# A change to a kernel

A Trainium2 kernel in Tile for eight cores. Each change is traced through the code before it is run; then its result is given, and at the end why.

## The inputs

From the reference program:

~~~python
kernel_name = 'mk_seq_preln_d2_jaxref_r8_fc35a2'
~~~

The reference program's inputs, by name, type and shape, before any split over the cores:

~~~text
L0_attn_x: bfloat16 [16, 256, 256]
L0_attn_wq: bfloat16 [256, 256]
L0_attn_wk: bfloat16 [256, 256]
L0_attn_wv: bfloat16 [256, 256]
L0_attn_wo: bfloat16 [256, 256]
L0_ffn_w_gate_up: bfloat16 [2048, 256]
L0_ffn_w_down: bfloat16 [256, 1024]
L1_attn_Wq: bfloat16 [256, 256]
L1_attn_bq: bfloat16 [256]
L1_attn_Wk: bfloat16 [256, 64]
L1_attn_bk: bfloat16 [64]
L1_attn_Wv: bfloat16 [256, 64]
L1_attn_bv: bfloat16 [64]
L1_attn_Wo: bfloat16 [64, 256]
L1_attn_bo: bfloat16 [256]
L1_ffn_Wg: bfloat16 [8, 256]
L1_ffn_W1: bfloat16 [8, 176, 256]
L1_ffn_W2: bfloat16 [8, 176, 256]
L1_ffn_W3: bfloat16 [8, 256, 176]
~~~

## The kernel

This version passes the check below.

~~~python
from contextlib import nullcontext
import numpy as np
import ml_dtypes
from concourse import bass, mybir
F32 = mybir.dt.float32
BF16 = mybir.dt.bfloat16
ALU = mybir.AluOpType
ACTF = mybir.ActivationFunctionType
AX = mybir.AxisListType
LAG = 1
LO, HI = 1e-30, 1e30
WARM = 13
FILL = (12, 0)
SPLIT = 5
HEAD = 3
TANH = set()
KDT = F32
def input_shard_spec():
    return {"L0_attn_x": (("core_a", "core_b", "hbm"), None, None)}
def _consts():
    ident = np.eye(128)
    r = np.arange(128)
    dup = ((r[:, None] // 32 == r[None, :] // 32) & (r[:, None] % 16 == r[None, :] % 16)).astype(np.float64)
    inv = 1.0 / 10000.0 ** (np.arange(8) * 2.0 / 16)
    ang = np.arange(256)[None, :] * inv[r % 8][:, None]
    rr = (r % 32)[:, None]
    cs = np.where(rr < 16, np.cos(ang), np.where(rr < 24, -np.sin(ang), np.sin(ang)))
    mneg = np.where(r[None, :] <= r[:, None], 0.0, -30000.0)
    c1 = np.concatenate([ident, dup, cs, mneg], axis=1)
    sel8 = np.zeros((8, 128))
    for i in range(128):
        sel8[i // 16, i] = 0.5
    ones = np.ones((8, 256))
    c2 = np.concatenate([sel8, ones], axis=1)
    return c1.astype(ml_dtypes.bfloat16), c2.astype(ml_dtypes.bfloat16)
def kernel(tc, ins, outs):
    nc = tc.nc
    out = outs[0]
    c1_np, c2_np = _consts()
    c1_d = nc.inline_tensor(c1_np, name="kc1")
    c2_d = nc.inline_tensor(c2_np, name="kc2")
    V, S, G, T = nc.vector, nc.scalar, nc.gpsimd, nc.tensor
    with tc.sbuf_pool(name="w", bufs=1) as wp, tc.sbuf_pool(name="a", bufs=5) as ap, \
            tc.sbuf_pool(name="h", bufs=2) as hp, \
            tc.psum_pool(name="pa", bufs=2) as pa_, tc.psum_pool(name="pc", bufs=1) as pc:
        kept = {}
        def keep_(shape, dt, name):
            if name not in kept:
                kept[name] = wp.tile(shape, dt, name=name)
            return kept[name]
        def wt_(s, shape, dt=F32):
            return pc.tile(shape, dt, name=f"w{s}")
        def st_(s, shape, dt=F32):
            return pa_.tile(shape, dt, name=f"s{s}")
        def acc_(s, shape):
            return pc.tile(shape, F32, name=f"acc{s}")
        xin = [keep_([128, 2, 256], BF16, name=f"xin{s}") for s in range(2)]
        def load(name, shape, src, eng):
            t = keep_(shape, BF16, name=name)
            eng.dma_start(out=t[:], in_=src)
            return t
        def load_w(key, cols, eng):
            return load("w_" + key, [128, 2, cols], ins[key].rearrange("(k p) c -> p k c", p=128), eng)
        xsrc = lambda s: ins["L0_attn_x"][s].rearrange("(t p) d -> p t d", p=128)
        nc.sync.dma_start(out=xin[0][:], in_=xsrc(0))
        wq = load_w("L0_attn_wq", 256, nc.scalar)
        nc.sync.dma_start(out=xin[1][:], in_=xsrc(1))
        wk = load_w("L0_attn_wk", 256, nc.scalar)
        wv = load_w("L0_attn_wv", 256, nc.sync)
        c1 = load("c1", [128, 640], c1_d[:, :], nc.scalar)
        wo = load_w("L0_attn_wo", 256, nc.sync)
        ident = c1[:, 0:128]
        dup = c1[:, 128:256]
        cs = c1[:, 256:512]
        mneg = c1[:, 512:640]
        wz = keep_([128, 512], BF16, name="wz")
        V.memset(wz[:], 0.0)
        wd = keep_([128, 1], F32, name="wd")
        S.activation(out=wd[:], in_=wz[:, 0:1], func=ACTF.Exp)
        pz = acc_(1, [128, 512])
        for _ in range(WARM):
            T.matmul(pz[:], wz[:, 0:128], wz[:], start=True, stop=True)
        nhalf = keep_([128, 2], F32, name="nhalf")
        G.memset(nhalf[:], -0.5)
        vaug = []
        for s in range(2):
            a = keep_([128, 2, 16, 17], BF16, name=f"va0_{s}")
            G.memset(a[:, :, :, 16:17], 1.0)
            b = keep_([128, 2, 4, 17], BF16, name=f"va1_{s}")
            G.memset(b[:, :, :, 16:17], 1.0)
            vaug.append((a, b))
        ones = keep_([128, 128], BF16, name="ones")
        G.memset(ones[:], 1.0)
        nms = []
        for s in range(2):
            nms.append([])
            for i in range(2):
                t = keep_([128, 2, 128], BF16, name=f"nm{s}{i}")
                G.memset(t[:], 0.0)
                nms[s].append(t)
        def pad_l0(w, name):
            t = keep_([128, 2, 4, 128], BF16, name=name)
            tv = t[:].rearrange("p k g (j r) -> p (k g j) r", r=32)
            nv = w[:].rearrange("p k (h i) -> p (k h) i", i=16)
            V.tensor_copy(out=tv[:, :, 0:16], in_=nv)
            V.tensor_copy(out=tv[:, :, 16:24], in_=nv[:, :, 8:16])
            V.tensor_copy(out=tv[:, :, 24:32], in_=nv[:, :, 0:8])
            return t
        W = {}
        def prep0():
            W["q0"] = pad_l0(wq, "wqp")
            W["k0"] = pad_l0(wk, "wkp")
        def prep_ffn():
            W["c2"] = load("c2", [8, 384], c2_d[:, :], nc.sync)
            W["guT"] = keep_([128, 2, 2048], BF16, name="wguT")
            nc.sync.dma_start_transpose(out=W["guT"][:], in_=ins["L0_ffn_w_gate_up"][:, :])
            W["dT"] = keep_([128, 8, 256], BF16, name="wdT")
            nc.sync.dma_start_transpose(out=W["dT"][:], in_=ins["L0_ffn_w_down"][:, :])
        def prep_l1_loads():
            W["l1q"] = load_w("L1_attn_Wq", 256, nc.sync)
            W["l1k"] = load_w("L1_attn_Wk", 64, nc.sync)
            W["l1v"] = load_w("L1_attn_Wv", 64, nc.sync)
            W["l1o"] = load("l1o", [64, 256], ins["L1_attn_Wo"][:, :], nc.sync)
            bias = keep_([1, 640], BF16, name="bias")
            for key, lo, n in (("bq", 0, 256), ("bk", 256, 64), ("bo", 384, 256)):
                nc.sync.dma_start(out=bias[0:1, lo:lo + n], in_=ins["L1_attn_" + key][None, :])
            W["bias"] = bias
            W["bvc"] = load("bvc", [64, 1], ins["L1_attn_bv"][:, None], nc.sync)
            W["wg8"] = load("wg8", [8, 256], ins["L1_ffn_Wg"][:, :], nc.sync)
        def prep_moe_loads():
            w3n = keep_([128, 2, 8, 176], BF16, name="w3n")
            for k in range(2):
                nc.sync.dma_start(out=w3n[:, k], in_=ins["L1_ffn_W3"][:, k * 128:(k + 1) * 128, :].rearrange("e d h -> d e h"))
            W["w3n"] = w3n
            for i in (1, 2):
                W[f"w{i}T"] = keep_([128, 2, 1408], BF16, name=f"w{i}T")
                nc.sync.dma_start_transpose(out=W[f"w{i}T"][:], in_=ins[f"L1_ffn_W{i}"].rearrange("e h d -> (e h) d"))
        def prep_moe():
            w3p = keep_([128, 2, 11, 8, 16], BF16, name="w3p")
            W["w3T"] = keep_([128, 11, 256], BF16, name="w3T")
            for k in range(2):
                for e in range(0, 8, 2):
                    G.tensor_copy(out=w3p[:, k, :, e:e + 2].rearrange("p c e q -> p e c q"),
                                  in_=W["w3n"][:, k, e:e + 2].rearrange("p e (q c) -> p e c q", q=16))
                    if e % 4:
                        yield 0.5
                nc.sync.dma_start_transpose(out=W["w3T"][:, :, k * 128:(k + 1) * 128], in_=w3p[:, k].rearrange("p c e q -> p (c e q)"))
            W["wgT"] = keep_([128, 2, 8], BF16, name="wgT")
            pg = wt_(1, [128, 2, 256], BF16)
            for k in range(2):
                T.transpose(pg[:, k, 0:8], W["wg8"][:, k * 128:(k + 1) * 128], ident[0:8, 0:8])
            V.tensor_copy(out=W["wgT"][:], in_=pg[:, :, 0:8])
            pw = wt_(1, [128, 8])
            for k in range(2):
                T.matmul(pw[:], ones[:], W["wgT"][:, k, :], start=(k == 0), stop=(k == 1))
            W["wsum"] = keep_([128, 8], F32, name="wsum")
            V.tensor_copy(out=W["wsum"][:], in_=pw[:])
        def make_idf():
            W["idf"] = keep_([128, 128], F32, name="idf")
            with tc.issue_after(W["pow"].ins):
                G.tensor_copy(out=W["idf"][:], in_=ident)
        def pad_l1(src, dst, f=1.0):
            sv = src.rearrange("p h (i a) -> p h a i", a=2)
            d0 = dst[:, :, 0:16].rearrange("p h (a i) -> p h a i", a=2)
            for o, i in ((d0, sv), (dst[:, :, 16:24], sv[:, :, 1, :]), (dst[:, :, 24:32], sv[:, :, 0, :])):
                if f == 1.0:
                    G.tensor_copy(out=o, in_=i)
                else:
                    G.tensor_scalar_mul(o, i, f)
        def gsum(src, n, P, name):
            v = src.rearrange("p h (g d) -> p h g d", g=4)
            a = keep_([P, n, 16], F32, name=name + "a")
            b = keep_([P, n, 16], F32, name=name + "b")
            G.tensor_add(out=a[:], in0=v[:, :, 0, :], in1=v[:, :, 1, :])
            G.tensor_add(out=b[:], in0=v[:, :, 2, :], in1=v[:, :, 3, :])
            G.tensor_add(out=a[:], in0=a[:], in1=b[:])
            return a
        def prep_l1():
            l1qs = gsum(W["l1q"][:].rearrange("p k (h c) -> p (k h) c", c=64), 8, 128, "l1qs")
            W["q1"] = keep_([128, 2, 128], BF16, name="l1qp")
            pad_l1(l1qs[:], W["q1"][:].rearrange("p k (h r) -> p (k h) r", r=32), 0.25)
            yield 1
            W["k1"] = keep_([128, 2, 128], BF16, name="l1kp")
            pad_l1(W["l1k"][:].rearrange("p k (h c) -> p (k h) c", c=16), W["k1"][:].rearrange("p k (h r) -> p (k h) r", r=32))
            yield 1
            bias = W["bias"]
            bqs = gsum(bias[0:1, 0:256].rearrange("p (h c) -> p h c", c=64), 4, 1, "bqs")
            W["bq"] = keep_([1, 128], BF16, name="bqp")
            pad_l1(bqs[:], W["bq"][:].rearrange("p (h r) -> p h r", r=32), 0.25)
            yield 1
            W["bk"] = keep_([1, 128], BF16, name="bkp")
            pad_l1(bias[0:1, 256:320].rearrange("p (h c) -> p h c", c=16), W["bk"][:].rearrange("p (h r) -> p h r", r=32))
            yield 1
            one = W["c2"][0:1, 128:384]
            pb = wt_(1, [128, 2])
            T.matmul(pb[:, 0:1], W["bq"][0:1, :], one[:, 0:1], start=True, stop=True)
            T.matmul(pb[:, 1:2], W["bk"][0:1, :], one[:, 0:1], start=True, stop=True)
            W["bcol"] = keep_([128, 2], F32, name="bcol")
            V.tensor_copy(out=W["bcol"][:], in_=pb[:])
            bvr = keep_([64, 128], BF16, name="bvr")
            G.tensor_copy(out=bvr[:], in_=W["bvc"][:].to_broadcast([64, 128]))
            pcv = wt_(1, [128, 256])
            T.matmul(pcv[:], bvr[:], W["l1o"][:], start=True, stop=False)
            T.matmul(pcv[:], one[:, 0:128], bias[0:1, 384:640], start=False, stop=True)
            W["cvec"] = keep_([128, 256], F32, name="cvec")
            V.tensor_copy(out=W["cvec"][:], in_=pcv[:])
        wo_mm = {}
        def fill(s, n, after):
            if n:
                pz = acc_(s, [128, 512])
                with tc.issue_after(after.ins):
                    for _ in range(n):
                        T.matmul(pz[:, 0:256], wz[:, 0:128], wz[:, 0:256], start=True, stop=True)
        def resid_stats(res, parts, x, stats, keep=None):
            lst = [ap.tile([128, 6], F32, name=f"lnst{t}") for t in range(2)]
            lve = [ap.tile([128, 1], F32, name=f"lnve{t}") for t in range(2)]
            lmv = keep[0:2] if keep else [ap.tile([128, 2], F32, name=f"lnmv{t}") for t in range(2)]
            lrs = keep[2:4] if keep else [ap.tile([128, 1], F32, name=f"lnrs{t}") for t in range(2)]
            for t in range(2):
                if parts is not None:
                    V.tensor_add(out=res[:, t, :], in0=parts[t], in1=x[:, t, :])
                V.bn_stats(out=lst[t][:], in_=res[:, t, :])
            for t in range(2):
                V.bn_aggr(out=lmv[t][:], in_=lst[t][:])
                V.tensor_scalar_add(lve[t][:], lmv[t][:, 1:2], 1e-5)
                W["pow"] = G.tensor_tensor(out=lrs[t][:], in0=lve[t][:], in1=nhalf[:, 0:1], op=ALU.pow)
            stats[:] = list(zip(lmv, lrs))
        def transp(s, src, name):
            ps = wt_(s, [128, 2, 256], BF16)
            for t in range(2):
                for k in range(2):
                    T.transpose(ps[:, k, t * 128:(t + 1) * 128], src[:, t, k * 128:(k + 1) * 128], ident)
            dst = ap.tile([128, 2, 256], BF16, name=name, bufs=2)
            S.copy(out=dst[:], in_=ps[:])
            return dst
        def layernorm_T(s, x, st, xnT=None):
            xn = ap.tile([128, 2, 256], BF16, name="xn")
            ps = wt_(s, [128, 2, 256], BF16)
            xnT = ap.tile([128, 2, 256], BF16, name="xnT") if xnT is None else xnT
            for t in range(2):
                mv, rs = st[t]
                V.tensor_scalar(xn[:, t, :], x[:, t, :], mv[:, 0:1], rs[:, 0:1], ALU.subtract, ALU.mult)
                for k in range(2):
                    T.transpose(ps[:, k, t * 128:(t + 1) * 128], xn[:, t, k * 128:(k + 1) * 128], ident)
                S.copy(out=xnT[:, :, t * 128:(t + 1) * 128], in_=ps[:, :, t * 128:(t + 1) * 128])
            return xnT
        BLK = ((0, 0, 0), (128, 128, 0), (256, 128, 128))
        acts, count = {}, {}
        def preload(func, key=None):
            if key is not None:
                count[key] = count.get(key, 0) + 1
                if count[key] % 2:
                    return
            d = ap.tile([128, 1], F32, name="wd2")
            with tc.issue_after(acts[0].ins), tc.issue_after(acts[1].ins):
                S.activation(out=d[:], in_=wz[:, 0:1], func=func)
        def heads1(s, st, va, at):
            qk, kd, _ = st
            po = acc_(s, [128, 2, 4, 17])
            ps, pt = {}, {}
            def score(h):
                r0 = h * 32
                p = ps[h] = st_(s, [128, 384])
                for lo, n, q0 in ((0, 128, 0), (128, 256, 128)):
                    T.matmul(p[:, lo:lo + n], qk[r0:r0 + 32, 0, q0:q0 + 128], kd[r0:r0 + 32, 0:n],
                             start=(lo == 0), stop=False, skip_group_check=True)
                for lo in (0, 256):
                    T.matmul(p[:, lo:lo + 128], ident, mneg, start=False, stop=True, skip_group_check=True)
            def soft(h):
                p = ps[h]
                nm = [ap.tile([128, 1], F32, name=f"nm{s}{t}") for t in range(2)]
                e = pt[h] = ap.tile([128, 384], BF16, name=f"pt{s}")
                for t, lo, n in ((0, 0, 128), (1, 128, 256)):
                    V.tensor_reduce(out=nm[t][:], in_=p[:, lo:lo + n], axis=AX.X, op=ALU.max, negate=True)
                for t, lo, n in ((0, 0, 128), (1, 128, 256)):
                    acts[s] = S.activation(out=e[:, lo:lo + n], in_=p[:, lo:lo + n], func=ACTF.Exp, bias=nm[t][:])
            def value(h):
                pp = wt_(s, [128, 384], BF16)
                for lo in (0, 128, 256):
                    T.transpose(pp[:, lo:lo + 128], pt[h][:, lo:lo + 128], ident)
                e = ap.tile([128, 384], BF16, name=f"ptT{s}")
                if h in (1, 3):
                    V.tensor_copy(out=e[:], in_=pp[:])
                else:
                    S.copy(out=e[:], in_=pp[:])
                T.matmul(po[:, 0, h, :], e[:, 0:128], va[:, 0, h, :], start=True, stop=True)
                T.matmul(po[:, 1, h, :], e[:, 128:256], va[:, 0, h, :], start=True, stop=False)
                T.matmul(po[:, 1, h, :], e[:, 256:384], va[:, 1, h, :], start=False, stop=True)
            score(0)
            yield 0.5
            score(1)
            for h in range(4):
                soft(h)
                yield 0.5
                if h + 2 < 4:
                    score(h + 2)
                value(h)
                yield 0.5
            preload(ACTF.Silu, "a1")
            rec = ap.tile([128, 2, 4], F32, name="rec1")
            V.reciprocal(rec[:], po[:, :, :, 16])
            V.tensor_mul(out=at[:, :, 0:64].rearrange("p t (h c) -> p t h c", c=16), in0=po[:, :, :, 0:16],
                         in1=rec[:, :, :, None].to_broadcast([128, 2, 4, 16]))
        def attention(x, s, l1, res, ln, use_max=True):
            nh = 4 if l1 else 16
            ng = nh // 4
            va = vaug[s][1 if l1 else 0]
            xnT = layernorm_T(s, x, ln)
            yield 4
            st = {}
            def front_a(g):
                pqk = wt_(s, [128, 2, 256])
                for i, w in enumerate((W["q1"], W["k1"]) if l1 else (W["q0"], W["k0"])):
                    for k in range(2):
                        lw = w[:, k, :] if l1 else w[:, k, g, :]
                        T.matmul(pqk[:, i, :], lw, xnT[:, k, :], start=(k == 0), stop=(k == 1))
                qk = ap.tile([128, 2, 256], BF16, name=f"qk{s}")
                if l1:
                    for i in (1, 0):
                        V.scalar_tensor_tensor(qk[:, i, :], pqk[:, i, :], W["bcol"][:, i:i + 1], cs, ALU.add, ALU.mult)
                else:
                    W["rope", s, g] = V.tensor_mul(out=qk[:], in0=pqk[:], in1=cs[:, None, :].to_broadcast([128, 2, 256]))
                st[g] = [qk, None, None]
            def front_b(g):
                pkd = wt_(s, [128, 256], KDT)
                T.matmul(pkd[:], dup, st[g][0][:, 1, :], start=True, stop=True)
                kd = ap.tile([128, 256], BF16, name=f"kd{s}")
                V.tensor_copy(out=kd[:], in_=pkd[:])
                st[g][1] = kd
            def rowmax(g):
                qk, kd, _ = st[g]
                nm = nms[s][g % 2]
                for j in range(4):
                    r0 = j * 32
                    pm = st_(s, [128, 384])
                    for lo, q0, k0 in BLK:
                        T.matmul(pm[:, lo:lo + 128], qk[r0:r0 + 32, 0, q0:q0 + 128], kd[r0:r0 + 32, k0:k0 + 128],
                                 start=(lo == 0), stop=(lo == 128), skip_group_check=True)
                    for lo in (0, 256):
                        T.matmul(pm[:, lo:lo + 128], ident, mneg, start=False, stop=True, skip_group_check=True)
                    V.tensor_reduce(out=nm[:, 0, r0:r0 + 1], in_=pm[:, 0:128], axis=AX.X, op=ALU.max, negate=True)
                    V.tensor_reduce(out=nm[:, 1, r0:r0 + 1], in_=pm[:, 128:384], axis=AX.X, op=ALU.max, negate=True)
                    yield 0.6
                pnm = wt_(s, [128, 256], BF16)
                for t in range(2):
                    T.transpose(pnm[:, t * 128:(t + 1) * 128], nm[:, t, :], ident)
                nmT = ap.tile([128, 256], BF16, name=f"nmT{s}")
                V.tensor_copy(out=nmT[:], in_=pnm[:])
                st[g][2] = nmT
            at = ap.tile([128, 2, 256], BF16, name="at", bufs=2)
            def scores(g, j):
                qk, kd, nmT = st[g]
                ps = []
                for jj in (j, j + 1):
                    ps.append(st_(s, [128, 384]))
                for lo, n, kc in ((0, 256, 0), (256, 128, 1)):
                    q0 = 256 - n
                    for i in range(2):
                        r0 = (j + i) * 32
                        T.matmul(ps[i][:, lo:lo + n], kd[r0:r0 + 32, kc * 128:(kc + 1) * 128], qk[r0:r0 + 32, 0, q0:256],
                                 start=(lo == 0), stop=not use_max, skip_group_check=True)
                    if use_max:
                        for i in range(2):
                            r0 = (j + i) * 32
                            T.matmul(ps[i][:, lo:lo + n], ones[r0:r0 + 32, :], nmT[r0:r0 + 32, q0:256], start=False, stop=True, skip_group_check=True)
                pts = []
                for i in range(2):
                    pt = ap.tile([128, 384], BF16, name=f"pt{s}")
                    acts[s] = S.activation(out=pt[:], in_=ps[i][:], func=ACTF.Exp, scale=0.25)
                    dv = pt[:].rearrange("p (c q) -> p c q", q=128)[:, 0:3:2, :]
                    G.affine_select(out=dv, in_=dv, pattern=[[0, 2], [1, 128]], compare_op=ALU.is_ge, fill=0.0, base=0, channel_multiplier=-1)
                    pts.append(pt)
                st[g, j] = pts
            def values(g, j):
                for i in range(2):
                    h = g * 4 + j + i
                    pt = st[g, j][i]
                    if h % 8 == 0:
                        st["po"] = acc_(s, [128, 2, 8, 17])
                    po = st["po"]
                    T.matmul(po[:, 0, h % 8, :], pt[:, 0:128], va[:, 0, h, :], start=True, stop=True)
                    T.matmul(po[:, 1, h % 8, :], pt[:, 128:256], va[:, 0, h, :], start=True, stop=False)
                    T.matmul(po[:, 1, h % 8, :], pt[:, 256:384], va[:, 1, h, :], start=False, stop=True)
                if h % 8 == 7 or h == nh - 1:
                    norm(h // 8)
            def norm(hb):
                n = min(8, nh)
                po = st["po"]
                rec = recs[s][:, hb] if not l1 else ap.tile([128, 2, 8], F32, name="rec")
                V.reciprocal(rec[:, :, 0:n], po[:, :, 0:n, 16])
                V.tensor_mul(out=at[:, :, hb * 128:hb * 128 + n * 16].rearrange("p t (h c) -> p t h c", c=16), in0=po[:, :, 0:n, 0:16],
                             in1=rec[:, :, 0:n, None].to_broadcast([128, 2, n, 16]))
            front_a(0)
            yield 1
            front_b(0)
            pv = wt_(s, [128, 2, 256])
            for t in range(2):
                o = pv[:, t, 0:nh * 16]
                for k in range(2):
                    T.matmul(o, xnT[:, k, t * 128:(t + 1) * 128], (W["l1v"] if l1 else wv)[:, k, :], start=(k == 0), stop=(k == 1))
            S.copy(out=va[:, :, :, 0:16], in_=pv[:, :, 0:nh * 16].rearrange("p t (h c) -> p t h c", c=16))
            yield 1
            if l1:
                yield from heads1(s, st[0], va, at)
            prev = None
            for g in range(0 if l1 else ng):
                if use_max:
                    yield from rowmax(g)
                for j in (0, 2):
                    scores(g, j)
                    yield 0.5
                    if g + 1 < ng:
                        (front_a if j == 0 else front_b)(g + 1)
                        yield 0.5
                    if prev is not None:
                        values(*prev)
                        yield 0.5
                    prev = (g, j)
            if not l1:
                preload(ACTF.Silu, "a0")
                values(*prev)
            pw = None
            if not l1:
                aT = transp(s, at, "aT")
                pw = wt_(s, [128, 2, 256])
                for t in range(2):
                    for k in range(2):
                        mm = T.matmul(pw[:, t, :], aT[:, k, t * 128:(t + 1) * 128], wo[:, k, :], start=(k == 0), stop=(k == 1))
            else:
                xb = ap.tile([128, 2, 256], F32, name="xb", bufs=2)
                for t in range(2):
                    G.tensor_add(out=xb[:, t, :], in0=x[:, t, :], in1=W["cvec"][:])
                pa = wt_(s, [64, 256], BF16)
                for t in range(2):
                    T.transpose(pa[:, t * 128:(t + 1) * 128], at[:, t, 0:64], ident)
                aT = ap.tile([64, 256], BF16, name="aT1")
                S.copy(out=aT[:], in_=pa[:])
                pw = wt_(s, [128, 2, 256])
                for t in range(2):
                    mm = T.matmul(pw[:, t, :], aT[:, t * 128:(t + 1) * 128], W["l1o"][:], start=True, stop=True)
                x = xb
            resid_stats(res, [pw[:, t, :] for t in range(2)], x, ln)
            wo_mm[s] = mm
            yield 3
        def up(s, c, lg, lu, xnT, name):
            pb = (wt_ if c % 3 == 2 and (name == "hh" or c >= 8) else st_)(s, [128, 2, 256])
            for i, lw in enumerate((lg, lu)):
                for k in range(2):
                    T.matmul(pb[:, i, :], lw(k), xnT[:, k, :], start=(k == 0), stop=(k == 1))
            a = ap.tile([128, 256], F32, name="sg")
            h = (hp.tile([128, 256], BF16, name=f"hm{c}") if name == "hm" else hh[s][c] if c < HEAD else ap.tile([128, 256], BF16, name=name))
            if (s, name) in TANH:
                th = ap.tile([128, 256], F32, name="th")
                S.activation(out=th[:], in_=pb[:, 0, :], func=ACTF.Tanh, scale=0.5)
                V.scalar_tensor_tensor(a[:], th[:], 1.0, pb[:, 0, :], ALU.add, ALU.mult)
                V.scalar_tensor_tensor(h[:], a[:], 0.5, pb[:, 1, :], ALU.mult, ALU.mult)
            else:
                acts[s] = S.activation(out=a[:], in_=pb[:, 0, :], func=ACTF.Silu)
                W[name, s] = V.tensor_mul(out=h[:], in0=pb[:, 1, :], in1=a[:])
            return h
        def down(acc, h, w, first, last):
            for t in range(2):
                r = T.matmul(acc[:, t * 256:(t + 1) * 256], h[:, t * 128:(t + 1) * 128], w, start=(first and t == 0), stop=last, skip_group_check=True)
            return r
        def ffn_chunk(s, c):
            return up(s, c, lambda k: W["guT"][:, k, c * 128:(c + 1) * 128], lambda k: W["guT"][:, k, 1024 + c * 128:1024 + (c + 1) * 128], xnf[s], "hh")
        def ffn_head(x, s, ln, use_max):
            layernorm_T(s, x, ln, xnf[s])
            if s == 1 and not use_max:
                fill(s, FILL[0], wo_mm[s])
            yield 4
            for c in range(HEAD):
                hs[s].append(ffn_chunk(s, c))
                yield 1
        def ffn_tail(x, s, res, ln, prep):
            acc = acc_(s, [128, 512])
            for c in range(HEAD, 8):
                hs[s].append(ffn_chunk(s, c))
                yield 1
                if c - HEAD < 4:
                    with tc.issue_after(W["hh", s].ins), (tc.issue_after(W["pow"].ins) if W["pow"] else nullcontext()):
                        next(prep, None)
                for n in range(max(0, c - 3) if c > HEAD else 0, c - 2):
                    down(acc, hs[s][n], W["dT"][:, n, :], n == 0, False)
            for c in range(5, 8):
                mm = down(acc, hs[s][c], W["dT"][:, c, :], False, c == 7)
            resid_stats(res, [acc[:, t * 256:(t + 1) * 256] for t in range(2)], x, ln)
            with tc.issue_after(W["hh", s].ins), tc.issue_after(W["pow"].ins), tc.issue_after(mm.ins):
                for _ in prep:
                    pass
            yield 3
        def moe(x, s, res, st):
            xh = ap.tile([128, 2, 256], BF16, name="xh", bufs=2)
            xl = ap.tile([128, 2, 256], BF16, name="xl", bufs=2)
            pxT = st_(s, [128, 2, 256])
            for t in range(2):
                c = slice(t * 128, (t + 1) * 128)
                for k in range(2):
                    T.transpose(pxT[:, k, c], x[:, t, k * 128:(k + 1) * 128], W["idf"][:])
                S.copy(out=xh[:, :, c], in_=pxT[:, :, c])
                V.tensor_sub(out=xl[:, :, c], in0=pxT[:, :, c], in1=xh[:, :, c])
            xnT = layernorm_T(s, x, st)
            if s == 1:
                fill(s, FILL[1], wo_mm[s])
            yield 4
            gate = {}
            def gating():
                pgs = wt_(s, [128, 2, 8])
                for t in range(2):
                    for n, (src, k) in enumerate(((xh, 0), (xh, 1), (xl, 0), (xl, 1))):
                        T.matmul(pgs[:, t, :], src[:, k, t * 128:(t + 1) * 128], W["wgT"][:, k, :], start=(n == 0), stop=(n == 3))
                sc = ap.tile([128, 2, 8], F32, name="sc")
                m8 = ap.tile([128, 2, 8], F32, name="m8")
                e8 = ap.tile([128, 2, 8], F32, name="e8")
                ge = ap.tile([128, 2, 8], F32, name="ge")
                for t in range(2):
                    mv, rs = st[t]
                    V.scalar_tensor_tensor(sc[:, t, :], W["wsum"][:], mv[:, 0:1], pgs[:, t, :], ALU.mult, ALU.subtract)
                    V.tensor_scalar(sc[:, t, :], sc[:, t, :], rs[:, 0:1], -1.0, ALU.mult, ALU.mult)
                for t in range(2):
                    V.max(out=m8[:, t, :], in_=sc[:, t, :])
                mh = ap.tile([128, 2, 1], F32, name="mh")
                V.tensor_add(out=mh[:], in0=m8[:, :, 0:1], in1=m8[:, :, 1:2])
                V.tensor_tensor(out=ge[:], in0=sc[:], in1=m8[:, :, 1:2].to_broadcast([128, 2, 8]), op=ALU.is_ge)
                for t in range(2):
                    V.scalar_tensor_tensor(e8[:, t, :], mh[:, t, :].to_broadcast([128, 8]), -0.5, sc[:, t, :], ALU.mult, ALU.add)
                S.activation(out=e8[:], in_=e8[:], func=ACTF.Tanh)
                yield 1
                wt = ap.tile([128, 2, 8], BF16, name="wt")
                V.scalar_tensor_tensor(wt[:], e8[:], 1.0, ge[:], ALU.add, ALU.mult)
                pwt = wt_(s, [8, 256], BF16)
                for t in range(2):
                    T.transpose(pwt[:, t * 128:(t + 1) * 128], wt[:, t, :], ident)
                wT = ap.tile([8, 256], BF16, name="wT")
                V.tensor_copy(out=wT[:], in_=pwt[:])
                pwb = wt_(s, [128, 256])
                T.matmul(pwb[:], W["c2"][:, 0:128], wT[:], start=True, stop=True)
                wb = ap.tile([128, 256], BF16, name="wb")
                S.copy(out=wb[:], in_=pwb[:])
                gate["wb"] = wb
            hs = []
            w1v = [W[n][:].rearrange("p k (m c) -> p k c m", c=11) for n in ("w1T", "w2T")]
            acc = acc_(s, [128, 512])
            gt_ = gating()
            done = 0
            for c in range(11):
                hs.append(up(s, c, lambda k: w1v[0][:, k, c], lambda k: w1v[1][:, k, c], xnT, "hm"))
                yield 1
                for _ in range(2):
                    if next(gt_, None) is not None:
                        yield 0.5
                if "wb" in gate:
                    while (done <= c - 2 or c == 10) and done < (11 if s == 0 else SPLIT):
                        h2 = ap.tile([128, 256], BF16, name="h2")
                        (V if done in (0, 1, 9, 10) else G).tensor_mul(out=h2[:], in0=hs[done][:], in1=gate["wb"][:])
                        down(acc, h2, W["w3T"][:, done, :], done == 0, done == 10)
                        done += 1
                        yield 0.3
            h2s = {}
            for t in range(2):
                for n in range(done, 11):
                    if t == 0:
                        h2s[n] = hp.tile([128, 256], BF16, name=f"h2_{n}", bufs=1)
                        (V if n >= 8 else G).tensor_mul(out=h2s[n][:], in0=hs[n][:], in1=gate["wb"][:])
                    T.matmul(acc[:, t * 256:(t + 1) * 256], h2s[n][:, t * 128:(t + 1) * 128], W["w3T"][:, n, :], start=False, stop=(n == 10), skip_group_check=True)
                V.tensor_add(out=res[:, t, :], in0=acc[:, t * 256:(t + 1) * 256], in1=x[:, t, :])
                if s == 1:
                    send(1 + t, every[1][t], res[:, t, :])
            if s == 0:
                send(0, every[0], res[:].rearrange("p t d -> p (t d)"))
            yield 2
        recs = [keep_([128, 2, 2, 8], F32, name=f"recs{s}") for s in range(2)]
        xnf = [keep_([128, 2, 256], BF16, name=f"xnf{s}") for s in range(2)]
        hh = [[keep_([128, 256], BF16, name=f"hh{s}{c}") for c in range(HEAD)] for s in range(2)]
        hs = [[], []]
        def layer0(s, use_max):
            ln = []
            hs[s].clear()
            resid_stats(xs[s][0], None, None, ln)
            if s == 0 and not use_max:
                prep0()
            yield from attention(xs[s][0], s, False, xs[s][1], ln, use_max)
            if s == 1 and not use_max:
                W["safe"] = count_safe()
            yield from ffn_head(xs[s][1], s, ln, use_max)
        def tail0(s):
            yield from ffn_tail(xs[s][1], s, xs[s][2], lns[s], (prep_l1, prep_moe)[s]())
        def layer1(s):
            yield from attention(xs[s][2], s, True, xs[s][3], lns[s])
            for cost in moe(xs[s][3], s, mine[s], lns[s]):
                yield cost * (0.6 if s == 0 else 1.0)
        lns = [[], []]
        def count_safe():
            ok = []
            for s in range(2):
                r = recs[s][:].rearrange("p b t h -> p (b t h)")
                ge = ap.tile([128, 32], F32, name="okge")
                V.tensor_scalar(ge[:], r, LO, None, ALU.is_ge)
                o = ap.tile([128, 32], BF16, name="ok")
                V.scalar_tensor_tensor(o[:], r, HI, ge[:], ALU.is_le, ALU.mult)
                ok.append(o)
            pk = st_(1, [1, 64])
            for s in range(2):
                T.matmul(pk[:, s * 32:s * 32 + 32], ones[:, 0:1], ok[s][:], start=True, stop=True)
            tot = keep_([1, 1], F32, name="oktot")
            V.tensor_reduce(out=tot[:], in_=pk[:], axis=AX.X, op=ALU.add)
            n = keep_([1, 1], mybir.dt.int32, name="okn")
            V.tensor_copy(out=n[:], in_=tot[:])
            return n
        def prep_chain():
            prep_ffn()
            prep_l1_loads()
            prep_moe_loads()
            yield 6
            make_idf()
        mine = [keep_([128, 2, 256], BF16, name=f"mine{s}") for s in range(2)]
        every = [keep_([128, 8, 512], BF16, name="every0"), [keep_([128, 8, 256], BF16, name=f"every1{t}") for t in range(2)]]
        xs = [[xin[s]] + [keep_([128, 2, 256], F32, name=f"x{i}_{s}") for i in (1, 2, 3)] for s in range(2)]
        groups = [list(range(8))]
        def advance(live, until):
            while live:
                e = min(live, key=lambda e: e[0])
                try:
                    e[0] += next(e[1])
                except StopIteration:
                    live.remove(e)
                    if e[2] == until:
                        return
        ov = out[:, :, :].rearrange("(r s) (t p) d -> s p r t d", s=2, p=128)
        cc = None
        def send(i, dst, src):
            cc.remote_dma_broadcast_einops(dst[:], src, remote_sem=cc.sems[i], repeat="R p f -> S p R f")
            cc.wait_inc(cc.sems[i], 16, acquire=[dst[:]])
            if i == 0:
                for r in range(0, 8, 2):
                    nc.sync.dma_start(out=ov[0, :, r], in_=dst[:, r, :].rearrange("p (t d) -> p t d", t=2))
                    nc.sync.dma_start(out=ov[0, :, r + 1], in_=dst[:, r + 1, :].rearrange("p (t d) -> p t d", t=2))
            else:
                for r in range(0, 8, 2):
                    eng = nc.sync if r % 4 == 0 else nc.scalar
                    eng.dma_start(out=ov[1, :, r:r + 2, i - 1], in_=dst[:, r:r + 2, :])
        live = [[0.0, layer0(0, False), 0], [LAG, layer0(1, False), 1], [9.0, prep_chain(), 2]]
        advance(live, -1)
        safe = nc.values_load(W["safe"][0:1, 0:1], min_val=0, max_val=8192)
        last = (dict(acts), dict(W), dict(wo_mm), [list(h) for h in hs], [list(l) for l in lns])
        def rest():
            nonlocal cc
            W["pow"] = None
            advance([[0.0, tail0(0), 0], [LAG, tail0(1), 1]], -1)
            preload(ACTF.Exp)
            gt = keep_([128, 2], BF16, name="gt")
            gate_ins = G.tensor_copy(out=gt[:], in_=W["w3T"][:, 10, 127:129])
            tc.hold_ready_signals(groups, gate_ins.ins)
            with tc.collective(replica_groups=groups, shared_outs=[every[0][:], every[1][0][:], every[1][1][:]], sems=3) as cc:
                advance([[0.0, layer1(0), 0], [LAG, layer1(1), 1]], -1)
        with tc.If(safe >= 8192, preferred_fallthrough_block=True) as cmp:
            rest()
        with cmp.Else():
            for d, k in zip((acts, W, wo_mm), last):
                d.clear()
                d.update(k)
            for i in range(2):
                lns[i].clear()
            advance([[0.0, layer0(0, True), 0], [LAG, layer0(1, True), 1]], -1)
            rest()
~~~

## The check

Each version is built for the chip and then run in the instruction-level simulator with its race detector on. The run must end, and the outputs must be finite and agree with the reference within bounds. A version can fail by a data race, a semaphore race, a deadlock, NaN or inf, wrong values, a read of memory that it has not written, or a refusal by the build. The simulator fills memory that was never written with NaN and refuses most reads of bytes that still belong to an earlier tile. Tile gives a tile its slot at its first write; tiles of one tag take their slots in the order in which the code first writes them, while other ready work may be reordered; a deadlock over slots is found when the kernel is built. The race detector takes semaphore waits and drains, with what follows from them, as order. Queue order serves between TensorE's matmuls and transposes, except in the row-tile case below; on another engine it does not order a compute instruction's write after an earlier compute instruction's read, whatever the distance. It also counts as data races, when nothing orders them, two engines on one PSUM bank and 32-partition quadrant, reads included; two matmuls from different row tiles of one tiling mode into one bank and quadrant; and two Pool instructions in which different Q7 cores both read or both write the same 16 partitions, the cores being counted from each operand's start partition. A wait on an engine's compute instruction covers its earlier compute instructions. Most reads of SBUF or PSUM bytes last written under another tensor's name are refused, padding included.

## Change 1, to the kernel above

~~~diff
--- before.py
+++ after.py
@@ -653,7 +653,8 @@
             tc.hold_ready_signals(groups, gate_ins.ins)
             with tc.collective(replica_groups=groups, shared_outs=[every[0][:], every[1][0][:], every[1][1][:]], sems=3) as cc:
                 advance([[0.0, layer1(0), 0], [LAG, layer1(1), 1]], -1)
-        with tc.If(safe >= 8192, preferred_fallthrough_block=True) as cmp:
+        pid = nc.partition_id()
+        with tc.If(safe - pid * 100 >= 8192 - 350, preferred_fallthrough_block=True) as cmp:
             rest()
         with cmp.Else():
             for d, k in zip((acts, W, wo_mm), last):
~~~

### Trace

1. The diff has one hunk, which touches two lines.
 - `pid = nc.partition_id()` is new. It adds one run-time scalar per core and no tile, PSUM bank, pool tag or DMA.
 - `tc.If(safe >= 8192, ...)` becomes `tc.If(safe - pid * 100 >= 8192 - 350, ...)`. It alters which core enters `rest()` directly and which enters `cmp.Else()`. Both bodies are unchanged.

2. Value of `safe`. `recs[s]` is `[128, 2, 2, 8]`, which is 32 columns per sequence. `count_safe` writes 1 or 0 into `o`, and matmuls with `ones[:, 0:1]` sum over 128 partitions into `pk[1, 64]`. The reduction gives at most 128 * 64 = 8192, exact in fp32. With ordinary drawn inputs every reciprocal of an exp sum lies between `LO` and `HI`, so every core has 8192.

3. The condition by core, against 7842.
 - pid 0: 8192, true. pid 1: 8092, true. pid 2: 7992, true. pid 3: 7892, true.
 - pid 4: 7792, false. pid 5: 7692, pid 6: 7592 and pid 7: 7492, all false.
 So cores 0 to 3 take the first body and cores 4 to 7 take the Else. The smallest real difference is 7492, so no negative value arises at run time, although the declared range `min_val=0` minus 700 would allow one.

4. Is the expression legal? `safe` comes from `values_load` and is already compared in a `tc.If`. The change adds a multiply by a constant and a subtract, and expressions of run-time values lower to register operations. No printed line shows `partition_id` itself; nothing printed forbids it. This stays a small build risk.

5. Does the Else body compute the right layer 0? It restores `acts`, `W` and `wo_mm` from `last`, clears `lns`, and runs `layer0(0, True)` and `layer0(1, True)`. `hs[s].clear()` drops the handles appended in the first body. `W["q0"]` and `W["k0"]` were made before the branch, and `prep0` is skipped since `use_max` is True; that is consistent.

6. `rowmax(g)`, first trip g=0, j=0: `pm` takes three 128-column blocks and the mask on blocks 0 and 256, and the negated maxima go to `nm[:, 0, 0:1]` and `nm[:, 1, 0:1]`. Only columns 0, 32, 64 and 96 of `nm` are ever written, and `G.memset(t[:], 0.0)` covers the rest. After the transpose, `ones[r0:r0 + 32, :]` against `nmT[r0:r0 + 32, ...]` sums one maximum and 31 zeros. The last trip, g=3, uses `nms[s][1]` in the same way. The bf16 rounding of a maximum is common to the whole row and cancels in `norm`.

7. PSUM in that path: the score and the `ones` matmul for one `i` share row tile r0. The pair i=0, 1 goes to two `st_` slots, hence two banks. In `pm` the 32-row matmuls and the 128-row mask matmul differ in tiling mode, and `heads1` runs the same mix. No collision between row tiles of one mode appears.

8. Second `rest()`: its `prep_l1` and `prep_moe` write through `keep_`, so they refill the same tiles from restored loads. The `"a0"` count advances by two per pass, so its parity holds. `va` keeps its ones column, since `S.copy` writes only 0:16.

9. Can the two halves meet in the exchange? Each branch traces its own `tc.collective(... sems=3)`. The destinations `every[...]` are the same kept tiles in either branch, with bufs=1, so one address is expected. `cc.remote_dma_broadcast_einops` increments `cc.sems[i]` on all peers and `cc.wait_inc(cc.sems[i], 16, ...)` waits. If the two branches numbered these semaphores differently, cores 0 to 3 would wait for increments that cores 4 to 7 post elsewhere, which would hang. The numbering is in unseen code; the Trainium skill does not say how it is chosen.

10. Skew: cores 4 to 7 arrive later by a whole layer 0. `hold_ready_signals(groups, gate_ins.ins)` ties the ready signals to each core's own arrival in `rest()`, so an early sender is held until the late buffers are free. The wait has no time bound in the printed code. In the unchanged kernel `safe` is already each core's own count, so a split choice was always possible by design, and both bodies carry the same three sends in the same order.

11. Weighing: the values are right on both paths, and the detector sees the fallback path with its ordinary dependencies. The riskiest new access is a remote write from one branch into a core in the other. The shared `every` tiles and the matching `send` order support it, with the held ready signal covering the skew. The leading alternative is a hang from mismatched semaphores, then a refusal over `partition_id`. The forecast is a pass.

Verdict before the run: it passes the check (chance of passing: 62 in 100).

### Result

The version deadlocked.

~~~text
concourse.bass_interp.DeadlockException: Deadlock detected!
 Core 4 deadlocked waiting for Sem104 (collective_3_88), sem=8 is_ge 16 in instruction I-6362
 Core 4 deadlocked waiting for Sem105 (collective_4_88), sem=8 is_ge 16 in instruction I-6364
~~~

## Trying a fix

Step 9 named this hang. Sem104 and Sem105 on core 4 stop at 8 of 16: four senders in the Else times 2, while cores 0 to 3 post on their own arm's semaphores. The repair traces `rest()`, with its collective, once after the join; only layer 0 stays conditional.

~~~diff
--- before.py
+++ after.py
@@ -655,7 +655,5 @@
                 advance([[0.0, layer1(0), 0], [LAG, layer1(1), 1]], -1)
         pid = nc.partition_id()
-        with tc.If(safe - pid * 100 >= 8192 - 350, preferred_fallthrough_block=True) as cmp:
-            rest()
-        with cmp.Else():
+        with tc.If(safe - pid * 100 < 8192 - 350):
             for d, k in zip((acts, W, wo_mm), last):
                 d.clear()
@@ -664,3 +662,3 @@
                 lns[i].clear()
             advance([[0.0, layer0(0, True), 0], [LAG, layer0(1, True), 1]], -1)
-            rest()
+        rest()
~~~

All eight cores now run one collective with one set of semaphores, so each count reaches 16, and cores 4 to 7 still redo layer 0. What crosses the join lies in kept tiles (`xs`, `xnf`, `hh`), and `rest()` resets `W["pow"]`, so no `issue_after` names an instruction inside the arm. The new risks are slots and semaphore counts carried over the join, and the conditional without an Else; they weigh less than the fault removed. Chance of passing: 80 in 100.

The patched version passed the check.

The pass confirms that cores 4 to 7 can redo layer 0 and still meet cores 0 to 3 in one collective; the patched version was not run on a chip. The patch cures the fault and keeps the split by `pid`. It gives up the fall-through hint and the second trace of `rest()`. The restore from `last` now has nothing of `rest()` to undo. No other place needs mending.

## Why change 1 failed

The deciding rule is a settled fact: in a push, each sender adds 2 to every receiver's `remote_sem`, so 16 needs all eight cores on one collective. The unchanged condition had no term in the core number, and with ordinary inputs all cores chose alike. A chip would be harmed too: the Trainium skill's page on debugging hangs lists unsatisfiable semaphore waits as a usual cause of a kernel hang.

The trace in hindsight. Steps 9 and 10 went wrong. Step 9 named the hang, then set it aside as unseen numbering. The printed code shows `rest()` called under both `tc.If` and `cmp.Else()`, `cc` rebound through `nonlocal cc`, and so two `sems=3` requests in one program. Nothing printed makes them share, so the senders per collective, four of eight, should have been counted.

Step 10 closed on "a split choice was always possible by design". It took the passing kernel as proof for a case that its run need not enter. Equal order of the three sends does not make the semaphores equal. Step 11 went wrong in the same way: it took the shared `every` tiles and the matching order as support for a forecast of a pass, though neither bears on which semaphores a sender increments. The patched version shows that the split itself is harmless once one collective serves all cores.

Step 9 also said that `cc.wait_inc` waits; it only declares the count, and the later accesses of `dst` wait. The arithmetic of step 3 holds.

To carry over. When a change lets cores take different arms of a run-time `tc.If`, check whether each arm opens its own collective, and multiply the senders that reach each one by their increment. A collective whose count needs all eight cores must not be opened inside an arm that only some of them take.
